# A change to a kernel

A Trainium2 kernel in Tile. Each change is traced through the code before it is run; then its result is given, and at the end why.

## The inputs

From the reference program:

~~~python
kernel_name = 'mk_prb_d2_jaxref_r8_2dc23b'
~~~

The reference program's inputs, by name, type and shape:

~~~text
L0_attn_x: float32 [4, 1024, 128]
L0_attn_Wq: float32 [128, 128]
L0_attn_bq: float32 [128]
L0_attn_Wkv: float32 [16, 128]
L0_attn_bkv: float32 [16]
L0_attn_Wo: float32 [128, 128]
L0_attn_bo: float32 [128]
L0_ffn_q_w: float32 [1024, 128]
L0_ffn_k_w: float32 [1024, 128]
L0_ffn_v_w: float32 [64, 128, 128]
L0_ffn_o_w: float32 [64, 128, 128]
L0_ffn_sel_v_w: float32 [64, 128]
L0_ffn_sel_o_w: float32 [64, 128]
L0_ffn_route_scale: float32 [1]
L1_attn_Wq: float32 [128, 128]
L1_attn_bq: float32 [128]
L1_attn_Wk: float32 [128, 128]
L1_attn_bk: float32 [128]
L1_attn_Wv: float32 [128, 128]
L1_attn_bv: float32 [128]
L1_attn_Wo: float32 [128, 128]
L1_attn_bo: float32 [128]
L1_attn_proj: float32 [16, 64, 8]
L1_ffn_gate_w: float32 [128, 8]
L1_ffn_gate_b: float32 [8]
L1_ffn_w1: float32 [8, 128, 512]
L1_ffn_b1: float32 [8, 512]
L1_ffn_w2: float32 [8, 512, 128]
L1_ffn_b2: float32 [8, 128]
L1_ffn_ws1: float32 [128, 512]
L1_ffn_bs1: float32 [512]
L1_ffn_ws2: float32 [512, 128]
L1_ffn_bs2: float32 [128]
~~~

## The kernel

This version passes the check below. Parts that the changes do not touch are left out, as marked.

~~~python
from contextlib import ExitStack
import concourse.bass as bass
import concourse.tile as tile
from concourse import bass_isa, mybir
from concourse.bass import ds, ts
from concourse.masks import make_identity, make_upper_triangular
from concourse._compat import with_exitstack
F32 = mybir.dt.float32
I32 = mybir.dt.int32
BF16 = mybir.dt.bfloat16
AF = mybir.ActivationFunctionType
ALU = mybir.AluOpType
AX = mybir.AxisListType
PSUM = bass.MemoryType.PSUM
P = 128
B, T, D = 4, 1024, 128
NT = T // P
EPS_LN = 1e-5
NH, HD = 16, 8
NG = NH // 4
NPART = 3
NPAIR = NPART * NPART * HD
NSTACK = NPAIR + NPART
SCALING = HD ** -0.5
SH, SE = 8, 8
SSCALE = P ** -0.5
FJ = 64
FNORM = HD ** -0.25
FRATIO = FJ ** -0.5
EPS_FEAT, EPS_DEN = 1e-4, 1e-2
ME, MH = 8, 512
MHC = MH // P
TC = 512
MB = 256
SLOTS = B * T
NBLK = 2 * SLOTS // MB + ME - 1
PER = SLOTS // MB
ROW = D + 2
def bcast(ap, n):
    ap = ap.unsqueeze(len(ap.shape))
    return ap.to_broadcast(list(ap.shape[:-1]) + [n])
@with_exitstack
def two_layers(ctx: ExitStack, tc: tile.TileContext, a: dict, out: bass.AP):
    nc = tc.nc
    const = ctx.enter_context(tc.tile_pool(name="const", bufs=1))
    banks = ctx.enter_context(tc.tile_pool(name="banks", bufs=8, space=PSUM))
    rt = ctx.enter_context(tc.tile_pool(name="rt", bufs=1))
    ctx.enter_context(tc.manual_schedule(engines={mybir.EngineType.PE}))
    def small(name):
        return banks.tile([P, 512], F32, tag="small", name=name)
    accum = small
    def fixed(shape, name):
        return const.tile(shape, F32, tag=name, name=name)
    x = [fixed([P, NT, D], f"x{b}") for b in range(B)]
    def load_x(b):
        nc.sync.dma_start(x[b], a["x"][b].rearrange("(n p) d -> p n d", p=P))
    load_x(0)
    ident = fixed([P, P], "ident")
    make_identity(nc, ident)
    identb = const.tile([P, P], BF16, tag="identb", name="identb")
    nc.vector.tensor_copy(identb, ident)
    eps_ln = fixed([P, 1], "eps_ln")
    nc.gpsimd.memset(eps_ln, EPS_LN)
    first = fixed([P, SE], "first")
    for e in range(SE):
        nc.gpsimd.memset(first[:, e : e + 1], float(SE - e))
    sel = fixed([P, 2 * SH * SE], "sel")
    nc.sync.dma_start(sel[:, 0 : SH * SE], a["sel_vT"])
    nc.sync.dma_start(sel[:, SH * SE :], a["sel_oT"])
    rs = fixed([P, 1], "rs")
    nc.sync.dma_start(rs, a["route_scale"].unsqueeze(0).to_broadcast([P, 1]))
    wq0 = fixed([P, D], "wq0")
    nc.sync.dma_start(wq0, a["Wq0T"])
    bq0 = fixed([P, 1], "bq0")
    for g in range(NG):
        nc.sync.dma_start(
            bq0[ts(g, 4 * HD), :], a["bq0"][:, :, g].rearrange("i d -> (i d)").unsqueeze(1)
        )
    wk0 = fixed([P, NSTACK], "wk0")
    nc.gpsimd.memset(wk0[:, NPAIR:], 0.0)
    nc.sync.dma_start(
        wk0[:, 0:NPAIR].rearrange("e (r d) -> e r d", d=HD),
        a["Wkv0T"][:, 0:HD].unsqueeze(1).to_broadcast([P, NPAIR // HD, HD]),
    )
    bk0 = fixed([NSTACK, 1], "bk0")
    nc.gpsimd.memset(bk0, 1.0)
    keep = fixed([NSTACK, 2], "keep")
    nc.gpsimd.memset(keep, 0.0)
    minus1 = fixed([P, HD], "minus1")
    nc.gpsimd.memset(minus1, -1.0)
    for i in range(NPART):
        for j in range(NPART):
            r = 24 * i + HD * j
            nc.sync.dma_start(bk0[r : r + HD, :], a["bkv0"][0:HD].unsqueeze(1))
            for k in range(j):
                nc.sync.dma_start(keep[r : r + HD, k : k + 1], minus1[0:HD, 0:1])
    wv0 = fixed([P, HD], "wv0")
    nc.sync.dma_start(wv0, a["Wkv0T"][:, HD : 2 * HD])
    bv0 = fixed([P, HD], "bv0")
    nc.sync.dma_start(bv0, a["bkv0"][HD : 2 * HD].unsqueeze(0).to_broadcast([P, HD]))
    wo0 = fixed([P, D], "wo0")
    nc.sync.dma_start(wo0, a["Wo0T"])
    bo0 = fixed([P, D], "bo0")
    nc.sync.dma_start(bo0, a["bo0"].unsqueeze(0).to_broadcast([P, D]))
    xnT = [fixed([P, T], f"xnT{b}") for b in range(B)]
    gw = fixed([P, ME], "gw")
    gb = fixed([P, ME], "gb")
    NB = ME + 2
    comb = fixed([P, B, NT, NB], "comb")
    nc.gpsimd.memset(comb[:, :, :, ME:NB], 1.0)
    share = fixed([P, 2, B, NT], "share")
    before_me = fixed([P, P], "before_me")
    make_upper_triangular(nc, before_me, 1.0, diag=False)
    all_ones = fixed([P, P], "all_ones")
    nc.gpsimd.memset(all_ones, 1.0)
    begin = fixed([P, ME], "begin")
    nc.vector.tensor_scalar(begin, first, -float(SLOTS), float(SLOTS * SE), ALU.mult, ALU.add)
    filled = fixed([P, ME], "filled")
    nc.vector.tensor_copy(filled, begin)
    hbm = ctx.enter_context(tc.tile_pool(name="hbm", bufs=1, space=bass.MemoryType.DRAM))
    sorted_x = hbm.tile([ME * SLOTS + MB, ROW], F32, tag="sorted_x", name="sorted_x")
    sums = [hbm.tile([B * T + P, D], F32, tag=f"sum{q}", name=f"sum{q}") for q in range(2)]
    token = const.tile([P, B * NT + 1], I32, tag="token", name="token")
    nc.gpsimd.iota(token, pattern=[[P, B * NT + 1]], base=0, channel_multiplier=1)
    moments = {}
    def layernorm(layer, b, pool):
        mv = rt.tile([P, NT, 2], F32, tag="mv", name=f"mv{layer}_{b}")
        for n in range(NT):
            st = pool.tile([P, 6], F32, tag="st", name=f"st{layer}_{b}_{n}", bufs=2)
            nc.vector.bn_stats(st, x[b][:, n, :])
            nc.vector.bn_aggr(mv[:, n, :], st)
            if n % 2:
                yield
        rstd = rt.tile([P, NT], F32, tag="rstd", name=f"rstd{layer}_{b}")
        nc.scalar.activation(rstd, mv[:, :, 1], AF.Sqrt, bias=eps_ln)
        nc.vector.reciprocal(rstd, rstd)
        moments[b] = mv, rstd
        for q in range(NT // 4):
            xn = pool.tile([P, 4, D], F32, tag="xn", name=f"xn{layer}_{b}_{q}")
            for c in range(4):
                n = 4 * q + c
                nc.vector.tensor_scalar(
                    xn[:, c, :], x[b][:, n, :], mv[:, n, 0:1], rstd[:, n : n + 1],
                    ALU.subtract, ALU.mult,
                )
            yield
            pt = small(f"lnT{layer}_{b}_{q}")
            for c in range(4):
                nc.tensor.transpose(pt[:, ts(c, P)], xn[:, c, :], ident)
            nc.scalar.copy(xnT[b][:, ts(q, 512)], pt)
            yield
    def top_two(pool, v, groups, low, name, found, ohs=(None, None)):
        def new(n, shape):
            return pool.tile(shape, F32, tag="top_" + n, name=f"{name}_{n}")
        full = [P, groups, SE]
        fb = first.unsqueeze(1).to_broadcast(full)
        for k in range(2):
            m = new(f"m{k}", [P, groups])
            oh = new(f"oh{k}", full) if ohs[k] is None else ohs[k]
            r = new("r", [P, groups])
            nc.vector.tensor_reduce(m, v, axis=AX.X, op=ALU.max)
            nc.vector.tensor_tensor(oh, v, bcast(m, SE), ALU.is_equal)
            nc.vector.tensor_tensor(oh, oh, fb, ALU.mult)
            nc.vector.tensor_reduce(r, oh, axis=AX.X, op=ALU.max)
            nc.vector.tensor_tensor(oh, oh, bcast(r, SE), ALU.is_equal)
            if k == 0:
                nc.vector.scalar_tensor_tensor(v, oh, low, v, ALU.mult, ALU.add)
            found += [m, oh]
            yield
    def weigh(dst, oh0, w0, oh1, w1):
        nc.gpsimd.tensor_tensor(oh0, oh0, bcast(w0, SE), ALU.mult)
        nc.gpsimd.tensor_tensor(oh1, oh1, bcast(w1, SE), ALU.mult)
        nc.gpsimd.tensor_tensor(dst, oh0, oh1, ALU.add)
    def router(b):
        pl = small(f"router{b}")
        for n in range(NT):
            nc.tensor.matmul(
                pl[:, ts(n, ME)], lhsT=xnT[b][:, ts(n, P)], rhs=gw, start=True, stop=True
            )
        lg = rt.tile([P, NT, ME], F32, tag="lg", name=f"lg{b}")
        nc.vector.tensor_tensor(
            lg, pl[:, 0 : NT * ME].rearrange("p (n e) -> p n e", e=ME),
            gb.unsqueeze(1).to_broadcast([P, NT, ME]), ALU.add,
        )
        found = []
        yield from top_two(rt, lg, NT, -1e30, f"r{b}", found)
        m0, oh0, m1, oh1 = found
        mask = rt.tile([P, NT, ME], F32, tag="mask", name=f"mask{b}")
        nc.vector.tensor_tensor(mask, oh0, oh1, ALU.add)
        yield
        pc = small(f"before{b}")
        for k, m in enumerate((before_me, all_ones)):
            nc.tensor.matmul(
                pc[:, ts(k, NT * ME)], lhsT=m, rhs=mask.rearrange("p n e -> p (n e)"),
                start=True, stop=True,
            )
        pcv = pc[:, 0 : 2 * NT * ME].rearrange("p (k n e) -> p k n e", k=2, n=NT)
        for n in range(NT):
            nc.vector.tensor_tensor(mask[:, n, :], pcv[:, 0, n, :], filled, ALU.add)
            nc.vector.tensor_tensor(filled, pcv[:, 1, n, :], filled, ALU.add)
        slot = rt.tile([P, 2, NT], F32, tag="slot", name=f"slot{b}")
        for k, oh in enumerate((oh0, oh1)):
            to = rt.tile([P, NT, ME], F32, tag="to", name=f"to{b}_{k}")
            nc.vector.tensor_tensor(to, oh, mask, ALU.mult)
            nc.vector.tensor_reduce(slot[:, k, :], to, axis=AX.X, op=ALU.add)
        at_slot = rt.tile([P, 2, NT], I32, tag="at_slot", name=f"at_slot{b}")
        nc.vector.tensor_copy(at_slot, slot)
        ex = rt.tile([P, NT], F32, tag="ex", name=f"ex{b}")
        nc.vector.tensor_tensor(ex, m1, m0, ALU.subtract)
        nc.scalar.activation(ex, ex, AF.Exp)
        nc.vector.tensor_scalar(m0, ex, 1.0, None, ALU.add)
        nc.vector.reciprocal(share[:, 0, b, :], m0)
        nc.vector.tensor_tensor(share[:, 1, b, :], ex, share[:, 0, b, :], ALU.mult)
        weigh(comb[:, b, :, 0:ME], oh0, share[:, 0, b, :], oh1, share[:, 1, b, :])
        yield
        mv, rstd = moments[b]
        for n in range(NT):
            for k in range(2):
                xn = rt.tile([P, ROW], F32, tag="xslot", name=f"xslot{b}_{n}_{k}", bufs=2)
                nc.vector.tensor_scalar(
                    xn[:, 0:D], x[b][:, n, :], mv[:, n, 0:1], rstd[:, n : n + 1],
                    ALU.subtract, ALU.mult,
                )
                i = b * NT + n
                nc.gpsimd.tensor_copy(xn[:, D : D + 1].bitcast(I32), token[:, i : i + 1])
                nc.gpsimd.tensor_copy(xn[:, D + 1 : ROW], share[:, k, b, n : n + 1])
                nc.gpsimd.indirect_dma_start(
                    out=sorted_x[:, :],
                    out_offset=bass.IndirectOffsetOnAxis(ap=at_slot[:, k, n : n + 1], axis=0),
                    in_=xn[:, :], in_offset=None,
                )
            if n % 2:
                yield
    with ExitStack() as l0:
        pre = l0.enter_context(tc.tile_pool(name="pre0", bufs=1))
        wst = l0.enter_context(tc.tile_pool(name="wst", bufs=2))
        sw = l0.enter_context(tc.tile_pool(name="sw", bufs=2))
        at = l0.enter_context(tc.tile_pool(name="at", bufs=2))
        dram = l0.enter_context(tc.tile_pool(name="dram", bufs=2, space=bass.MemoryType.DRAM))
        def switch_gates(b):
            pr = sw.tile([P, NT, 2 * SH * SE], F32, tag="ps", name=f"pr{b}")
# ... lines 242 to 257 left out
            gates[b] = pre.tile([P, NT, 2 * SH * SE], F32, tag="gates", name=f"gates{b}", bufs=2)
            to = gates[b].rearrange("p n (g e) -> p (n g) e", e=SE)
            oh1 = sw.tile([P, SE, P], F32, tag="gs", name=f"g_oh1{b}", bufs=3)
# ... lines 261 to 263 left out
            den = pre.tile([P, ng], F32, tag="den", name=f"den{b}")
# ... lines 265 to 277 left out
        def mqa_prepare(b):
            qf = at.tile([P, T], F32, tag="f0", name=f"qf0_{b}", bufs=1)
# ... lines 280 to 288 left out
            qd = dram.tile([NPART, P, T], BF16, tag="qd0", name=f"qd0_{b}")
            for i in range(NPART):
                if i > 0:
                    nc.vector.tensor_tensor(qf, qf, qp, ALU.subtract)
                qp = at.tile([P, T], BF16, tag="qp0", name=f"qp0_{b}_{i}")
# ... lines 294 to 296 left out
            kf = at.tile([P, T], F32, tag="f0", name=f"kf0_{b}", bufs=1)[0:NSTACK, :]
            ks = at.tile([NSTACK, T], BF16, tag="ks0", name=f"ks0_{b}")
# ... lines 299 to 314 left out
            va = at.tile([P, NT, 32], F32, tag="va0", name=f"va0_{b}")
# ... lines 316 to 326 left out
            ob = at.tile([64, NH, NH, HD], F32, tag="ob0", name=f"ob0_{b}", bufs=1)
# ... lines 328 to 330 left out
        def mqa_load(b, g):
            qd = state[b][0]
            qs = at.tile([NSTACK, 4, T], BF16, tag="qs0", name=f"qs0_{b}_{g}", bufs=3)
            for i in range(NPART):
                for j in range(NPART):
                    r = 24 * i + HD * j
                    nc.sync.dma_start(
                        qs[r : r + HD],
                        qd[i, ts(g, 4 * HD), :].rearrange("(h d) t -> d h t", d=HD),
                    )
            queries[b, g] = qs
        def mqa_maxima(b, g):
            ks = state[b][1]
            qs = queries[b, g]
            nm = at.tile([P, 4, NT], F32, tag="nm0", name=f"nm0_{b}_{g}")
            halves = at.tile([P, 4, NT, 2], F32, tag="nmh0", name=f"nmh0_{b}_{g}")
# ... lines 347 to 361 left out
            nmp = at.tile([P, NT, NPART, 4], BF16, tag="nmp0", name=f"nmp0_{b}_{g}")
# ... lines 363 to 369 left out
            nmT = at.tile([NPART * 4, T], BF16, tag="nmT0", name=f"nmT0_{b}_{g}", bufs=1)
# ... lines 371 to 381 left out
        def mqa_values(b, g):
            _, ks, va, ob = state[b]
            qs = queries.pop((b, g))
            yield
            for c in range(2):
                ov = accum(f"ov{b}_{g}_{c}")
                ready = []
                def weigh_values():
                    for kt, pTs in ready:
                        for i, pT in enumerate(pTs):
                            nc.tensor.matmul(
                                ov[32 * i : 32 * i + 32, :], lhsT=va[:, kt, :], rhs=pT,
                                start=(kt == 0), stop=(kt == NT - 1),
                            )
                    ready.clear()
                for kt in range(NT):
                    pTs = []
                    for i in range(4):
# ... lines 400 to 404 left out
                        pT = at.tile(
# ... lines 406 to 416 left out
                os_ = at.tile([P, 512], F32, tag="os0", name=f"os0_{b}_{g}_{c}", bufs=1)
# ... lines 418 to 423 left out
                rc = at.tile([P, 4, 4], F32, tag="rc0", name=f"rc0_{b}_{g}_{c}")
                nc.vector.reciprocal(rc, pv[:, :, :, HD])
                for s in range(2):
                    rows = slice(64 * s, 64 * s + 64)
                    to = ob[:, ts(g, 4), ts(c, 8), :].rearrange("u i (k s) d -> u s k i d", s=2)
                    nc.vector.tensor_tensor(
                        to[:, s], pv[rows, :, :, 0:HD], bcast(rc[rows], HD), ALU.mult
                    )
        def mqa_out(b):
            ob = state.pop(b)[3]
            yield
            aT = at.tile([P, 64, NH], F32, tag="f0", name=f"aT0_{b}", bufs=1)
# ... lines 436 to 448 left out
            for q in range(2):
                po = small(f"o0p{b}_{q}")
                for c in range(4):
                    nc.tensor.matmul(
                        po[:, ts(c, P)], lhsT=aTf[:, ts(4 * q + c, P)], rhs=wo0,
                        start=True, stop=True,
                    )
                xs = x[b][:, ts(q, 4), :].rearrange("p n d -> p (n d)")
                nc.vector.tensor_tensor(xs, xs, po, ALU.add)
                yield
            if b == 0:
                nc.sync.dma_start(gw, a["gate_w"])
                nc.sync.dma_start(gb, a["gate_b"].unsqueeze(0).to_broadcast([P, ME]))
                empty = sw.tile([P, SE, P], F32, tag="gs", name="empty", bufs=3)
                empty = empty.rearrange("p e d -> p (e d)")[:, 0:ROW]
                nc.gpsimd.memset(empty, 0.0)
                for to in sums:
                    n = B * NT + 1
                    nc.sync.dma_start(
                        to.rearrange("(n p) d -> p n d", p=P),
                        empty[:, 0:D].unsqueeze(1).to_broadcast([P, n, D]),
                    )
                full = sw.tile([P, SE, P], F32, tag="gs", name="nobody", bufs=3)
                nobody = full.rearrange("p e d -> p (e d)")[:, 0:ROW]
                nc.gpsimd.memset(nobody, 0.0)
                nc.gpsimd.tensor_copy(
                    nobody[:, D : D + 1].bitcast(I32), token[:, B * NT : B * NT + 1]
                )
                n = (ME * SLOTS + MB) // P
                nc.sync.dma_start(
                    sorted_x.rearrange("(n p) d -> p n d", p=P),
                    nobody.unsqueeze(1).to_broadcast([P, n, ROW]),
                )
            yield from layernorm(1, b, pre)
            yield from router(b)
        def first_attention():
            groups = [(b, g) for b in range(B) for g in range(NG)]
            for r in range(len(groups) + 1):
                sub = []
                if r > 1 and groups[r - 2][1] == NG - 1:
                    sub.append(mqa_out(groups[r - 2][0]))
                if r > 0:
                    sub.append(mqa_values(*groups[r - 1]))
                if r < len(groups):
                    b, g = groups[r]
                    if g == NG - 1 and b + 1 < B:
                        while b + 1 not in rows:
                            yield
                        sub.append(mqa_prepare(b + 1))
                    elif g < NG - 1:
                        mqa_load(b, g + 1)
                    sub.append(mqa_maxima(b, g))
                while sub:
                    for it in list(sub):
                        if next(it, sub) is sub:
                            sub.remove(it)
                    yield
            yield from mqa_out(B - 1)
        gates = {}
        qkm = pre.tile([P, SH, P], F32, tag="qkm", name="qkm")
        unit = {}
        def switch_load(u):
            b, h = divmod(u, SH)
            vw = wst.tile([P, SE, P], F32, tag="vw", name=f"vw{u}")
            ow = wst.tile([P, SE, P], F32, tag="ow", name=f"ow{u}")
            if b == 0:
                qk = wst.tile([P, 2, P], F32, tag="qk", name=f"qk{u}")
                nc.sync.dma_start(qk[:, 0, :], a["q_wT"][:, ts(h, P)])
                nc.sync.dma_start(qk[:, 1, :], a["k_wT"][:, ts(h, P)])
                unit[u, "qk"] = qk
            nc.sync.dma_start(vw, a["v_w"][ts(h, SE)].rearrange("e d p -> d e p"))
            nc.sync.dma_start(ow, a["o_w"][ts(h, SE)].rearrange("e p d -> p e d"))
            unit[u, "w"] = vw.rearrange("d e p -> d (e p)"), ow.rearrange("p e d -> p (e d)")
        def switch_scores(u):
            if (u, "qk") not in unit:
                return
            qk = unit.pop((u, "qk"))
            pt = small(f"qkT{u}")
            for j in range(2):
                nc.tensor.transpose(pt[:, ts(j, P)], qk[:, j, :], ident)
            qkT = sw.tile([P, 512], F32, tag="cTs", name=f"qkT{u}")
# ... lines 530 to 534 left out
            )
            nc.vector.tensor_scalar(qkm[:, u, :], pa[:, 0:P], SSCALE, None, ALU.mult)
        def switch_queries(u):
            b, h = divmod(u, SH)
            qT = sw.tile([P, T], F32, tag="qTs", name=f"qTs{u}")
            for c in range(2):
                ps = small(f"qks{u}_{c}")
                nc.tensor.matmul(
                    ps, lhsT=qkm[:, h, :], rhs=xnT[b][:, ts(c, 512)], start=True, stop=True
                )
                nc.scalar.copy(qT[:, ts(c, 512)], ps)
            unit[u, "q"] = qT
        def add_experts(g):
            nc.gpsimd.tensor_tensor(g[:, 0:4, :], g[:, 0:4, :], g[:, 4:8, :], ALU.add)
            nc.gpsimd.tensor_tensor(g[:, 0:2, :], g[:, 0:2, :], g[:, 2:4, :], ALU.add)
        def switch_values(u, n):
            b, h = divmod(u, SH)
            if n == 0:
                unit[u, "v"] = sw.tile([P, NT, P], F32, tag="vs", name=f"vs{u}")
            v = unit[u, "v"]
            g = sw.tile([P, SE, P], F32, tag="gs", name=f"gv{u}_{n}", bufs=3)
            for c in range(2):
# ... lines 557 to 561 left out
                nc.vector.tensor_tensor(
                    g[:, ts(c, 4), :], pv.rearrange("p (e c) -> p e c", e=4),
                    bcast(gates[b][:, n, ds(h * SE + 4 * c, 4)], P), ALU.mult,
                )
            add_experts(g)
            nc.gpsimd.tensor_tensor(v[:, n, :], g[:, 0, :], g[:, 1, :], ALU.add)
        def switch_softmax(u, n):
            b, h = divmod(u, SH)
            qT = unit[u, "q"]
            p = sw.tile([P, T], F32, tag="ps", name=f"ps{u}_{n}")
# ... lines 572 to 577 left out
            nm = sw.tile([P, 1], F32, tag="nms", name=f"nms{u}_{n}")
            nc.vector.tensor_reduce(nm, p, axis=AX.X, op=ALU.max, negate=True)
            sm = sw.tile([P, 1], F32, tag="sms", name=f"sms{u}_{n}", bufs=2 * NT)
            nc.scalar.activation(p, p, AF.Exp, bias=nm, accum_out=sm)
            unit[u, "p", n], unit[u, "sum", n] = p, sm
        def switch_transpose(u, n):
            qg, qt = divmod(n, 4)
            if qt == 0:
                unit[u, "pT", qg] = sw.tile(
                    [P, NT, 512], F32, tag="pTs", name=f"pTs{u}_{qg}", bufs=1
                )
            p, pT = unit.pop((u, "p", n)), unit[u, "pT", qg]
            for k4 in range(2):
                pt = small(f"pTp{u}_{n}_{k4}")
# ... lines 592 to 595 left out
                if k4 == 0:
                    nc.vector.tensor_copy(dst, src)
                else:
                    nc.scalar.copy(dst, src)
        def switch_context(u, qg):
            pT, v = unit.pop((u, "pT", qg)), unit[u, "v"]
            cp = accum(f"cp{u}_{qg}")
            for kt in range(NT):
                nc.tensor.matmul(
                    cp, lhsT=v[:, kt, :], rhs=pT[:, kt, :],
                    start=(kt == 0), stop=(kt == NT - 1),
                )
            cT = sw.tile([P, 512], F32, tag="cTs", name=f"cTs{u}_{qg}")
            nc.scalar.copy(cT, cp)
            unit[u, "c", qg] = cT
        def switch_output(u, n):
            b, h = divmod(u, SH)
            qg, qt = divmod(n, 4)
            cT, sm = unit[u, "c", qg], unit.pop((u, "sum", n))
            nc.vector.reciprocal(sm, sm)
            go = sw.tile([P, SE], F32, tag="go", name=f"go{u}_{n}")
            nc.vector.tensor_scalar(
                go, gates[b][:, n, ds((SH + h) * SE, SE)], sm, None, ALU.mult
            )
            g = sw.tile([P, SE, P], F32, tag="gs", name=f"g_o{u}_{n}", bufs=3)
# ... lines 621 to 633 left out
        U = SH * B
        weights = (3.2, 2.2, 2.2, 1.8, 3.2, 2.2, 2.2, 1.8)
        steps0 = (NG * B + 1) * 38
        PACE = [w * steps0 / ((U - 0.5) * sum(weights)) for w in weights]
        LATER = {5: (4,), 6: (5,), 7: (6, 7)}
        VALUES = {1: (0,), 2: (1,), 3: (2, 3), **LATER}
        def run(it):
            for _ in it:
                pass
        def row_ahead(b):
            yield from layernorm(0, b, pre)
            rows.add(b)
            yield from switch_gates(b)
        rows = set()
        switch_load(0)
        run(layernorm(0, 0, pre))
        gates_0 = switch_gates(0)
        run(switch_scores(0))
        switch_queries(0)
        prepared = mqa_prepare(0)
        next(prepared)
        for b in range(1, B):
            load_x(b)
        steps = first_attention()
        credit = 0.0
        aside = None
        for u in range(U + 1):
            b, h = divmod(u, SH)
            for n in range(NT):
                def attend(share):
                    nonlocal credit
                    credit += share * PACE[n]
                    while credit >= 1.0:
                        credit -= 1.0
                        if next(steps, steps) is steps:
                            credit = -1e9
                if u == 0 and n < 4:
                    next(gates_0, None)
                    next(gates_0, None)
                    next(prepared, None)
                    next(prepared, None)
                    if n == 3:
                        run(gates_0)
                        run(prepared)
                if u == 0 and n == 0:
                    switch_load(1)
                elif n == 5 and u + 2 < U and u > 0 or u == 0 and n == 7:
                    switch_load(u + 2 if u else 2)
                if u < U:
                    switch_softmax(u, n)
                if u > 0 or n >= 4:
                    attend(0.4)
                if n > 0 and u < U:
                    switch_transpose(u, n - 1)
                elif n == 0 and u > 0:
                    switch_transpose(u - 1, NT - 1)
                if u > 0 and 1 <= n <= 3:
                    switch_output(u - 1, n + 3)
                    if n == 3:
                        switch_output(u - 1, NT - 1)
                elif u < U and n >= 5:
                    switch_output(u, n - 5)
                    if n == 7:
                        switch_output(u, 3)
                if u > 0 or n >= 4:
                    attend(0.3)
                if h == SH - 3 and n == 0 and b + 1 < B:
                    aside = row_ahead(b + 1)
                if aside is not None and next(aside, aside) is aside:
                    aside = None
                if u == 0:
                    if n == 3:
                        for i in range(NT):
                            switch_values(0, i)
                if u + 1 < U:
                    for i in ({4: range(4), **LATER} if u == 0 else VALUES).get(n, ()):
                        switch_values(u + 1, i)
                if n == 4 and u < U:
                    switch_context(u, 0)
                elif n == 0 and u > 0:
                    switch_context(u - 1, 1)
                if n == 5 and u + 1 < U:
                    scores = switch_scores(u + 1)
                if n in (5, 6) and u + 1 < U:
                    next(scores, None)
                if n == 7 and u + 1 < U:
                    switch_queries(u + 1)
                if u > 0 or n >= 4:
                    attend(0.3)
        run(steps)
    ctx.enter_context(
        tc.manual_schedule(engines={mybir.EngineType.PE, mybir.EngineType.SP})
    )
    fw = ctx.enter_context(tc.tile_pool(name="fw", bufs=1))
    fa = ctx.enter_context(tc.tile_pool(name="fa", bufs=1))
    ff = ctx.enter_context(tc.tile_pool(name="ff", bufs=2))
    nd = ctx.enter_context(tc.tile_pool(name="nd", bufs=2, space=bass.MemoryType.DRAM))
    def late(shape, name):
        return fw.tile(shape, F32, tag=name, name=name)
    w1a, bqk1 = {}, {}
    for n, bn in (("Wk1T", "bk1"), ("Wq1T", "bq1"), ("Wv1T", None)):
        w1a[n] = late([P, D], n)
        nc.sync.dma_start(w1a[n], a[n])
        if bn:
            bqk1[bn] = late([P, 1], bn)
            nc.sync.dma_start(bqk1[bn], a[bn].unsqueeze(1))
    bd = late([P, 4, FJ], "bd")
    nc.gpsimd.memset(bd, 0.0)
    for h in range(NH):
        queue = (nc.sync, nc.scalar)[h % 2]
        queue.dma_start(bd[HD * h : HD * (h + 1), h % 4, :], a["projT"][h])
    bdf = bd.rearrange("p h j -> p (h j)")
    b1 = late([P, ME + 1, MHC], "b1")
    nc.sync.dma_start(b1[:, 0:ME, :], a["b1T"])
    nc.sync.dma_start(b1[:, ME, :], a["bs1T"])
    ws1, ws2 = late([P, MH], "ws1"), late([P, MHC, D], "ws2")
    nc.sync.dma_start(ws1, a["ws1"])
    nc.sync.dma_start(ws2, a["ws2"].rearrange("(c p) d -> p c d", p=P))
    bv1 = late([P, D], "bv1")
    nc.sync.dma_start(bv1, a["bv1"].unsqueeze(0).to_broadcast([P, D]))
    hsum = late([P, NH], "hsum")
    nc.vector.tensor_reduce(
        hsum, ident.rearrange("p (h d) -> p h d", d=HD), axis=AX.X, op=ALU.add
    )
    nc.vector.tensor_scalar(hsum, hsum, 0.5, None, ALU.mult)
    ones = late([P, 2], "ones")
    nc.gpsimd.memset(ones, 1.0)
    bias2 = late([NB, D], "bias2")
    nc.sync.dma_start(bias2[0:ME, :], a["b2"])
    nc.sync.dma_start(bias2[ME : ME + 1, :], a["bs2"].unsqueeze(0))
    nc.sync.dma_start(bias2[ME + 1 : ME + 2, :], a["bo1"].unsqueeze(0))
    own = late([P, 2], "own")
    nc.gpsimd.memset(own, 0.0)
# ... lines 767 to 777 left out
    count = fw.tile([P, NBLK + 1], I32, tag="count", name="count")
    nc.gpsimd.iota(count, pattern=[[1, NBLK + 1]], base=0, channel_multiplier=0)
    num = late([P, NBLK + 1], "num")
    nc.vector.tensor_copy(num, count)
    def brief(k, n, m, name):
        t = fw.tile([P, 512], F32, tag=f"brief{k}", name=name)
        return t[:, 0 : n * m].rearrange("p (n m) -> p n m", m=m)
    nb = late([P, ME], "nb")
    nc.vector.tensor_tensor(nb, filled, begin, ALU.subtract)
    nc.vector.tensor_scalar(nb, nb, 1.0 / MB, None, ALU.mult)
    more = brief(0, ME, PER, "more")
    nc.vector.tensor_tensor(
        more, bcast(nb, PER), num[:, 0:PER].unsqueeze(1).to_broadcast([P, ME, PER]), ALU.is_gt
    )
    nc.vector.tensor_reduce(nb, more, axis=AX.X, op=ALU.add)
    upto = late([P, ME], "upto")
    nc.vector.tensor_copy(upto, nb)
    for e in range(1, ME):
        nc.vector.tensor_tensor(
            upto[:, e : e + 1], upto[:, e : e + 1], upto[:, e - 1 : e], ALU.add
        )
    past = brief(0, NBLK, ME, "past")
    full = [P, NBLK, ME]
    nc.vector.tensor_tensor(
        past, bcast(num[:, 0:NBLK], ME), upto.unsqueeze(1).to_broadcast(full), ALU.is_ge
    )
    of = late([P, 2, NBLK], "of")
# ... lines 805 to 813 left out
    block = fw.tile([P, 2, NBLK], I32, tag="block", name="block")
# ... lines 815 to 818 left out
    full = [P, NBLK, ME]
# ... lines 820 to 827 left out
    def project(b, n, wn, bn):
        dT = fa.tile([P, T], F32, tag=n + "T1", name=f"{n}T1_{b}", bufs=2 if n == "q" else 1)
        sq = fa.tile([P, T], F32, tag="sq1", name=f"{n}sq1_{b}")
# ... lines 831 to 840 left out
    def features(dT, r, name):
        dd = [small(f"dd{name}_{s}") for s in range(4)]
        for m in range(2):
            for s in range(4):
                rows = slice(32 * s, 32 * s + 32)
                nc.tensor.matmul(
                    dd[s][:, ts(m, 256)], lhsT=dT[rows, ts(2 * r + m, P)], rhs=bdf[rows, :],
                    start=True, stop=True,
                )
        return [d.rearrange("p (m h j) -> p m h j", m=2, h=4) for d in dd]
    def exps(dd, m, name):
        E = fa.tile([P, 2, 4, 4, FJ], F32, tag="E", name=name, bufs=7)
        for s in range(4):
            nc.vector.tensor_tensor(E[:, :, s], dd[s], bcast(m[:, :, s, :], FJ), ALU.subtract)
        Ef = E.rearrange("p m s h j -> p (m s h j)")
        nc.scalar.activation(Ef, Ef, AF.Exp)
        return E
# ... lines 858 to 860 left out
    def favor_keys(b):
# ... lines 862 to 881 left out
        dg = fa.tile([P, 2, NT, 4, 4], F32, tag="dg1", name=f"dg1_{b}", bufs=2)
        def diag(k, sq):
            dps = small(f"dg{b}_{k}")
            for n in range(NT):
                nc.tensor.matmul(
                    dps[:, ts(n, NH)], lhsT=sq[:, ts(n, P)], rhs=hsum, start=True, stop=True
                )
            nc.vector.tensor_copy(dg[:, k].rearrange("p n s h -> p (n s h)"), dps[:, 0:P])
# ... lines 890 to 901 left out
        sv = fa.tile([P, 2], F32, tag="sv", name=f"sv{b}")
        nc.vector.tensor_scalar(sv, vsum[:, 0:2], EPS_FEAT, None, ALU.mult)
        yield
        mk = fa.tile([P, NT, 4, 4], F32, tag="mk", name=f"mk{b}")
# ... lines 906 to 913 left out
        mx = fa.tile([P, 4, 4], F32, tag="mx", name=f"mx{b}")
# ... lines 915 to 917 left out
        stab = fa.tile([P, 4, 4], F32, tag="stab", name=f"stab{b}")
# ... lines 919 to 943 left out
        kvT = fa.tile([P, 2, 2, FJ], F32, tag="kvT", name=f"kvT{b}")
# ... lines 945 to 951 left out
        ks = fa.tile([P, 2], F32, tag="ks1", name=f"ks1_{b}", bufs=2)
        nc.vector.tensor_reduce(ks, kvT, axis=AX.XY, op=ALU.add)
# ... lines 954 to 961 left out
        kv = fa.tile([P, 2, 4, 32], F32, tag="kv", name=f"kvs{b}", bufs=2)
        nc.vector.tensor_copy(kv.rearrange("p c s d -> p (c s d)"), pt[:, 0 : 2 * P])
        favors[b] = qT, dg, kv, ks
    def favor_queries(b):
        qT, dg, kv, ks = favors.pop(b)
        qE, qfT = [], {}
        def ask(r):
            dd = features(qT, r, f"q{b}_{r}")
            mq = fa.tile([P, 2, 4, 4], F32, tag="mq", name=f"mq{b}_{r}", bufs=2)
            for s in range(4):
                nc.vector.tensor_reduce(mq[:, :, s, :], dd[s], axis=AX.X, op=ALU.max)
            nc.vector.tensor_tensor(mq, mq, dg[:, 1, ts(r, 2)], ALU.add)
            qE.append(exps(dd, mq, f"qE{b}_{r}"))
        def turn(r):
            q, half = divmod(r, 2)
            if half == 0:
                qfT[q] = fa.tile([P, 4, 2, 512], F32, tag="qfT", name=f"qfT{b}_{q}")
            for m in range(2):
                for s2 in range(2):
                    pt = small(f"qt{b}_{r}_{m}_{s2}")
                    for k in range(4):
                        s, c = 2 * s2 + k // 2, k % 2
                        nc.tensor.transpose(
                            pt[:, ts(k, P)],
                            qE[r][:, m, s, ts(c, 2), :].rearrange("p h j -> p (h j)"), ident,
                        )
                    dst = qfT[q][:, ts(s2, 2), :, ds(256 * half + P * m, P)]
                    src = pt.rearrange("p (s c q) -> p s c q", s=2, c=2)
                    if s2 == 0:
                        nc.vector.tensor_copy(dst, src)
                    else:
                        nc.scalar.copy(dst, src)
        oT, o, oTT = {}, {}, {}
        def outputs(q):
            oT[q] = fa.tile([P, 2, 512], F32, tag="oTf", name=f"oTf{b}_{q}")
# ... lines 997 to 1007 left out
        def normalise(q):
            o[q] = fa.tile([P, 4, 2, 4, 2, HD], F32, tag="o1", name=f"o1_{b}_{q}")
            nr = fa.tile([P, 2, 16, 2], F32, tag="nr", name=f"nr{b}_{q}")
# ... lines 1011 to 1028 left out
        def turn_back(q):
            pt = small(f"oT1p{b}_{q}")
            og = o[q].rearrange("p n c s r d -> p n (c s r d)")
            for n in range(4):
                nc.tensor.transpose(pt[:, ts(n, P)], og[:, n, :], ident)
            oTT[q] = fa.tile([P, 4, P], F32, tag="oT1", name=f"oT1_{b}_{q}")
            nc.scalar.copy(oTT[q].rearrange("p n d -> p (n d)"), pt)
        def add(q):
            pw = small(f"o1w{b}_{q}")
            for n in range(4):
                nc.tensor.matmul(
                    pw[:, ts(n, P)], lhsT=oTT[q][:, n, :], rhs=wo1, start=True, stop=True
                )
            xs = x[b][:, ts(q, 4), :].rearrange("p n d -> p (n d)")
            nc.vector.tensor_tensor(xs, xs, pw, ALU.add)
# ... lines 1044 to 1078 left out
    def shared():
        hTs, accs = {}, {}
        def second(t):
            pc = small(f"cT{t}")
            b, q = divmod(t, T // TC)
            for c in range(4):
                nc.tensor.matmul(
# ... lines 1086 to 1088 left out
            cT = ff.tile([NB, TC], F32, tag="cT", name=f"cTs{t}", bufs=1)
            nc.vector.tensor_copy(cT, pc[0:NB, :])
            py = small(f"py{t}")
            hT = hTs.pop(t)
            for c in range(MHC):
                nc.tensor.matmul(
                    py, lhsT=ws2[:, c, :], rhs=hT[:, c, :], start=(c == 0), stop=False
                )
            nc.tensor.matmul(py, lhsT=bias2, rhs=cT, start=False, stop=True)
            accs[t] = ff.tile([P, TC], F32, tag="acc", name=f"acc{t}", bufs=1)
            nc.scalar.copy(accs[t], py)
        def third(t):
            b, q = divmod(t, T // TC)
            acc = accs.pop(t)
            pt = small(f"yT{t}")
            for n in range(4):
                nc.tensor.transpose(pt[:, ts(n, P)], acc[:, ts(n, P)], ident)
            xs = x[b][:, ts(q, 4), :].rearrange("p n d -> p (n d)")
            nc.vector.tensor_tensor(xs, xs, pt, ALU.add)
        for t in range(B * T // TC + 1):
            if t < B * T // TC:
                b, q = divmod(t, T // TC)
                hT = hTs[t] = ff.tile([P, MHC, TC], F32, tag="hT", name=f"hT{t}", bufs=1)
                for c in range(MHC):
                    ph = small(f"ph{t}_{c}")
                    nc.tensor.matmul(
                        ph, lhsT=ws1[:, ts(c, P)], rhs=xnT[b][:, ts(q, TC)],
                        start=True, stop=True,
                    )
                    nc.scalar.activation(hT[:, c, :], ph, AF.Gelu, bias=b1[:, ME, c : c + 1])
            if t > 0:
                third(t - 1)
            yield
            if t < B * T // TC:
                second(t)
                yield
    def experts():
        rows_of = sorted_x.rearrange("(k q p) d -> k p q d", q=MB // P, p=P)
        loaded, turned, hidden = {}, {}, {}
        def load(j):
            at = nc.sync.value_load(block[0:1, 1, j : j + 1], min_val=0, max_val=ME * PER)
            e = nc.sync.value_load(block[0:1, 0, j : j + 1], min_val=0, max_val=ME - 1)
            xg = ff.tile([P, MB // P, ROW], F32, tag="xg", name=f"xg{j}", bufs=4)
            nc.sync.dma_start(xg, rows_of[ds(at, 1)].rearrange("o p q d -> p (o q) d"))
            w1 = ff.tile([P, MH], F32, tag="w1", name=f"w1_{j}", bufs=3)
            nc.sync.dma_start(w1, a["w1"][ds(e, 1)].rearrange("o d m -> d (o m)"))
            w2 = ff.tile([P, MHC, D], F32, tag="w2", name=f"w2_{j}", bufs=3)
            nc.sync.dma_start(w2, a["w2"][ds(e, 1)].rearrange("o (c p) d -> p (o c) d", p=P))
            loaded[j] = xg, w1, w2
        def turn(j):
            pt = small(f"xgT{j}")
            for q in range(MB // P):
                nc.tensor.transpose(pt[:, ts(q, P)], loaded[j][0][:, q, 0:D], ident)
            turned[j] = ff.tile([P, MB], F32, tag="xgT", name=f"xgT{j}")
            nc.vector.tensor_copy(turned[j], pt[:, 0:MB])
        def one(j):
            w1, xT = loaded[j][1], turned.pop(j)
            hT = hidden[j] = ff.tile([P, MHC, MB], F32, tag="hb", name=f"hb{j}")
            for c2 in range(MHC // 2):
                ph = small(f"pb{j}_{c2}")
                for k in range(2):
                    nc.tensor.matmul(
                        ph[:, ts(k, MB)], lhsT=w1[:, ts(2 * c2 + k, P)], rhs=xT,
                        start=True, stop=True,
                    )
                for k in range(2):
                    c = 2 * c2 + k
                    nc.scalar.activation(
                        hT[:, c, :], ph[:, ts(k, MB)], AF.Gelu, bias=b1s[:, j, c : c + 1]
                    )
        def two(j):
            xg, _, w2 = loaded.pop(j)
            hT = hidden.pop(j)
            py = small(f"pe{j}")
            for q in range(MB // P):
                for c in range(MHC):
                    nc.tensor.matmul(
                        py[:, ts(q, D)], lhsT=hT[:, c, ts(q, P)], rhs=w2[:, c, :],
                        start=(c == 0), stop=(c == MHC - 1),
                    )
            yb = ff.tile([P, MB // P, D], F32, tag="yb", name=f"yb{j}")
            for q in range(MB // P):
                nc.vector.tensor_scalar(
                    yb[:, q, :], py[:, ts(q, D)], xg[:, q, D + 1 : ROW], None, ALU.mult
                )
                nc.gpsimd.indirect_dma_start(
                    out=sums[q][:, :],
                    out_offset=bass.IndirectOffsetOnAxis(
                        ap=xg[:, q, D : D + 1].bitcast(I32), axis=0
                    ),
                    in_=yb[:, q, :], in_offset=None, compute_op=ALU.add,
                )
        for j in range(NBLK + 3):
            if j < NBLK:
                load(j)
            if 0 <= j - 1 < NBLK:
                turn(j - 1)
            if 0 <= j - 2 < NBLK:
                one(j - 2)
                yield
            if 0 <= j - 3 < NBLK:
                two(j - 3)
                yield
    def run(*its):
        its = list(its)
        while its:
            for it in list(its):
                if next(it, its) is its:
                    its.remove(it)
                yield
    def fill():
        yield from shared()
        yield from experts()
    filler = fill()
    due = 0.0
    for k, (rows_now, rate) in enumerate((
        ((0,), 0.84), ((0, 1), 0.45), ((1, 2), 0.45), ((2, 3), 0.45), ((3,), 1.2),
    )):
        its = [favor_queries(rows_now[0])] if k else [favor_keys(0)]
        its += [favor_keys(b) for b in rows_now[1:]]
        for _ in run(*its):
            due += rate
            while due >= 1.0:
                due -= 1.0
                next(filler, None)
    for _ in filler:
        pass
    for b in range(B):
        for q in range(T // TC):
            xs = x[b][:, ts(q, 4), :]
            for to in sums:
                y = ff.tile([P, MH], F32, tag="w1", name=f"y{b}_{q}", bufs=3)
                y = y.rearrange("p (n d) -> p n d", d=D)
                rows = to[ds(b * T + q * TC, TC), :]
                nc.sync.dma_start(y, rows.rearrange("(n p) d -> p n d", p=P))
                nc.vector.tensor_tensor(xs, xs, y, ALU.add)
            nc.sync.dma_start(out[b, ts(q, TC), :].rearrange("(n p) d -> p n d", p=P), xs)
def _layout(i):
    L0, F0, L1, F1 = "L0_attn_", "L0_ffn_", "L1_attn_", "L1_ffn_"
    return {
        "x": i[L0 + "x"],
        "Wq0T": i[L0 + "Wq"].T,
        "bq0": i[L0 + "bq"].reshape(NG, 4, HD).transpose(1, 2, 0),
        "Wkv0T": i[L0 + "Wkv"].T,
        "bkv0": i[L0 + "bkv"],
        "Wo0T": i[L0 + "Wo"].T,
        "bo0": i[L0 + "bo"],
        "q_wT": i[F0 + "q_w"].T,
        "k_wT": i[F0 + "k_w"].T,
        "v_w": i[F0 + "v_w"],
        "o_w": i[F0 + "o_w"],
        "sel_vT": i[F0 + "sel_v_w"].T,
        "sel_oT": i[F0 + "sel_o_w"].T,
        "route_scale": i[F0 + "route_scale"],
        "Wq1T": i[L1 + "Wq"].T,
        "bq1": i[L1 + "bq"],
        "Wk1T": i[L1 + "Wk"].T,
        "bk1": i[L1 + "bk"],
        "Wv1T": i[L1 + "Wv"].T,
        "bv1": i[L1 + "bv"],
        "Wo1T": i[L1 + "Wo"].T,
        "bo1": i[L1 + "bo"],
        "projT": i[L1 + "proj"].transpose(0, 2, 1),
        "gate_w": i[F1 + "gate_w"],
        "gate_b": i[F1 + "gate_b"],
        "w1": i[F1 + "w1"],
        "b1T": i[F1 + "b1"].reshape(ME, MHC, P).transpose(2, 0, 1),
        "w2": i[F1 + "w2"],
        "b2": i[F1 + "b2"],
        "ws1": i[F1 + "ws1"],
        "bs1T": i[F1 + "bs1"].reshape(MHC, P).T,
        "ws2": i[F1 + "ws2"],
        "bs2": i[F1 + "bs2"],
    }
def kernel(**inputs):
# ... lines 1264 to 1268 left out
    for name, v in _layout({k: _np.asarray(v) for k, v in inputs.items()}).items():
        v = _np.ascontiguousarray(v)
        arrays[f"in_{name}_dram"] = v
        args[name] = nc.dram_tensor(
            f"in_{name}_dram", v.shape, mybir.dt.from_np(v.dtype), kind="ExternalInput"
        ).ap()
    out = nc.dram_tensor("out_0_dram", (B, T, D), F32, kind="ExternalOutput").ap()
    with tile.TileContext(nc) as tc:
# ... lines 1277 to 1280 left out
~~~

## The check

Each version is built for the chip and then run in the instruction-level simulator with its race detector on. The run must end, and the outputs must be finite and agree with the reference within bounds. A version can fail by a data race, a semaphore race, a deadlock, NaN or inf, wrong values, a read of memory that it has not written, or a refusal by the build. The simulator fills memory that was never written with NaN and refuses most reads of bytes that still belong to an earlier tile. Tile gives a tile its slot at its first write; tiles of one tag take their slots in the order in which the code first writes them, while other ready work may be reordered; a deadlock over slots is found when the kernel is built. The race detector takes semaphore waits and drains, with what follows from them, as order. Queue order serves between TensorE's matmuls and transposes, except in the row-tile case below; on another engine it does not order a compute instruction's write after an earlier compute instruction's read, whatever the distance. It also counts as data races, when nothing orders them, two engines on one PSUM bank and 32-partition quadrant, reads included; two matmuls from different row tiles of one tiling mode into one bank and quadrant; and two Pool instructions in which different Q7 cores both read or both write the same 16 partitions, the cores being counted from each operand's start partition. A wait on an engine's compute instruction covers its earlier compute instructions. Most reads of SBUF or PSUM bytes last written under another tensor's name are refused, padding included.

## Change 1, to the kernel above

~~~diff
--- before.py
+++ after.py
@@ -118,10 +118,31 @@
     filled = fixed([P, ME], "filled")
     nc.vector.tensor_copy(filled, begin)
     hbm = ctx.enter_context(tc.tile_pool(name="hbm", bufs=1, space=bass.MemoryType.DRAM))
-    sorted_x = hbm.tile([ME * SLOTS + MB, ROW], F32, tag="sorted_x", name="sorted_x")
+    NSLOT = ME * SLOTS + 2 * P
+    sorted_x = hbm.tile([NSLOT, ROW], F32, tag="sorted_x", name="sorted_x")
     sums = [hbm.tile([B * T + P, D], F32, tag=f"sum{q}", name=f"sum{q}") for q in range(2)]
     token = const.tile([P, B * NT + 1], I32, tag="token", name="token")
     nc.gpsimd.iota(token, pattern=[[P, B * NT + 1]], base=0, channel_multiplier=1)
+    nobody = fixed([P, 2, ROW], "nobody")
+    nc.gpsimd.memset(nobody, 0.0)
+    number = const.tile([P, 2], I32, tag="number", name="number")
+    nc.gpsimd.iota(number, pattern=[[1, 2]], base=B * T, channel_multiplier=2)
+    nc.vector.tensor_scalar(
+        nobody[:, :, D].bitcast(I32), number, B * T + P - 1, None, ALU.bitwise_and
+    )
+    def clear():
+        for to, full, n in (
+            (sorted_x.rearrange("(n p k) d -> p n (k d)", p=P, k=2),
+             nobody.rearrange("p k d -> p (k d)"), NSLOT // (2 * P)),
+            (sums[0].rearrange("(n p) d -> p n d", p=P), nobody[:, 0, 0:D], B * NT + 1),
+            (sums[1].rearrange("(n p) d -> p n d", p=P), nobody[:, 0, 0:D], B * NT + 1),
+        ):
+            for k in range(0, n, 8):
+                m = min(8, n - k)
+                nc.sync.dma_start(
+                    to[:, k : k + m], full.unsqueeze(1).to_broadcast([P, m, full.shape[-1]])
+                )
+                yield
     moments = {}
     def layernorm(layer, b, pool):
         mv = rt.tile([P, NT, 2], F32, tag="mv", name=f"mv{layer}_{b}")
@@ -459,26 +480,6 @@
             if b == 0:
                 nc.sync.dma_start(gw, a["gate_w"])
                 nc.sync.dma_start(gb, a["gate_b"].unsqueeze(0).to_broadcast([P, ME]))
-                empty = sw.tile([P, SE, P], F32, tag="gs", name="empty", bufs=3)
-                empty = empty.rearrange("p e d -> p (e d)")[:, 0:ROW]
-                nc.gpsimd.memset(empty, 0.0)
-                for to in sums:
-                    n = B * NT + 1
-                    nc.sync.dma_start(
-                        to.rearrange("(n p) d -> p n d", p=P),
-                        empty[:, 0:D].unsqueeze(1).to_broadcast([P, n, D]),
-                    )
-                full = sw.tile([P, SE, P], F32, tag="gs", name="nobody", bufs=3)
-                nobody = full.rearrange("p e d -> p (e d)")[:, 0:ROW]
-                nc.gpsimd.memset(nobody, 0.0)
-                nc.gpsimd.tensor_copy(
-                    nobody[:, D : D + 1].bitcast(I32), token[:, B * NT : B * NT + 1]
-                )
-                n = (ME * SLOTS + MB) // P
-                nc.sync.dma_start(
-                    sorted_x.rearrange("(n p) d -> p n d", p=P),
-                    nobody.unsqueeze(1).to_broadcast([P, n, ROW]),
-                )
             yield from layernorm(1, b, pre)
             yield from router(b)
         def first_attention():
@@ -655,6 +656,7 @@
         for b in range(1, B):
             load_x(b)
         steps = first_attention()
+        cleared = clear()
         credit = 0.0
         aside = None
         for u in range(U + 1):
@@ -718,6 +720,8 @@
                     next(scores, None)
                 if n == 7 and u + 1 < U:
                     switch_queries(u + 1)
+                if n % 2 == 0 and u > 0:
+                    next(cleared, None)
                 if u > 0 or n >= 4:
                     attend(0.3)
         run(steps)
@@ -1124,25 +1128,30 @@
                 yield
     def experts():
         rows_of = sorted_x.rearrange("(k q p) d -> k p q d", q=MB // P, p=P)
-        loaded, turned, hidden = {}, {}, {}
+        loaded, seconds, turned, hidden, whose = {}, {}, {}, {}, {}
         def load(j):
             at = nc.sync.value_load(block[0:1, 1, j : j + 1], min_val=0, max_val=ME * PER)
+            xg = ff.tile([P, MB // P, ROW], F32, tag="xg", name=f"xg{j}", bufs=3)
+            nc.sync.dma_start(xg, rows_of[ds(at, 1)].rearrange("o p q d -> p (o q) d"))
             e = nc.sync.value_load(block[0:1, 0, j : j + 1], min_val=0, max_val=ME - 1)
-            xg = ff.tile([P, MB // P, ROW], F32, tag="xg", name=f"xg{j}", bufs=4)
-            nc.sync.dma_start(xg, rows_of[ds(at, 1)].rearrange("o p q d -> p (o q) d"))
             w1 = ff.tile([P, MH], F32, tag="w1", name=f"w1_{j}", bufs=3)
             nc.sync.dma_start(w1, a["w1"][ds(e, 1)].rearrange("o d m -> d (o m)"))
+            loaded[j] = xg, w1
+        def load_second(j):
+            e = nc.sync.value_load(block[0:1, 0, j : j + 1], min_val=0, max_val=ME - 1)
             w2 = ff.tile([P, MHC, D], F32, tag="w2", name=f"w2_{j}", bufs=3)
             nc.sync.dma_start(w2, a["w2"][ds(e, 1)].rearrange("o (c p) d -> p (o c) d", p=P))
-            loaded[j] = xg, w1, w2
+            seconds[j] = w2
         def turn(j):
             pt = small(f"xgT{j}")
             for q in range(MB // P):
                 nc.tensor.transpose(pt[:, ts(q, P)], loaded[j][0][:, q, 0:D], ident)
             turned[j] = ff.tile([P, MB], F32, tag="xgT", name=f"xgT{j}")
             nc.vector.tensor_copy(turned[j], pt[:, 0:MB])
+            whose[j] = ff.tile([P, MB // P, 2], F32, tag="whose", name=f"whose{j}", bufs=6)
+            nc.gpsimd.tensor_copy(whose[j], loaded[j][0][:, :, D:ROW])
         def one(j):
-            w1, xT = loaded[j][1], turned.pop(j)
+            w1, xT = loaded.pop(j)[1], turned.pop(j)
             hT = hidden[j] = ff.tile([P, MHC, MB], F32, tag="hb", name=f"hb{j}")
             for c2 in range(MHC // 2):
                 ph = small(f"pb{j}_{c2}")
@@ -1157,8 +1166,7 @@
                         hT[:, c, :], ph[:, ts(k, MB)], AF.Gelu, bias=b1s[:, j, c : c + 1]
                     )
         def two(j):
-            xg, _, w2 = loaded.pop(j)
-            hT = hidden.pop(j)
+            w2, hT, to = seconds.pop(j), hidden.pop(j), whose.pop(j)
             py = small(f"pe{j}")
             for q in range(MB // P):
                 for c in range(MHC):
@@ -1166,15 +1174,15 @@
                         py[:, ts(q, D)], lhsT=hT[:, c, ts(q, P)], rhs=w2[:, c, :],
                         start=(c == 0), stop=(c == MHC - 1),
                     )
-            yb = ff.tile([P, MB // P, D], F32, tag="yb", name=f"yb{j}")
+            yb = ff.tile([P, MB // P, D], F32, tag="yb", name=f"yb{j}", bufs=3)
             for q in range(MB // P):
                 nc.vector.tensor_scalar(
-                    yb[:, q, :], py[:, ts(q, D)], xg[:, q, D + 1 : ROW], None, ALU.mult
+                    yb[:, q, :], py[:, ts(q, D)], to[:, q, 1:2], None, ALU.mult
                 )
                 nc.gpsimd.indirect_dma_start(
                     out=sums[q][:, :],
                     out_offset=bass.IndirectOffsetOnAxis(
-                        ap=xg[:, q, D : D + 1].bitcast(I32), axis=0
+                        ap=to[:, q, 0:1].bitcast(I32), axis=0
                     ),
                     in_=yb[:, q, :], in_offset=None, compute_op=ALU.add,
                 )
@@ -1183,6 +1191,8 @@
                 load(j)
             if 0 <= j - 1 < NBLK:
                 turn(j - 1)
+            if 0 <= j - 1 < NBLK:
+                load_second(j - 1)
             if 0 <= j - 2 < NBLK:
                 one(j - 2)
                 yield
@@ -1213,16 +1223,24 @@
                 next(filler, None)
     for _ in filler:
         pass
-    for b in range(B):
-        for q in range(T // TC):
-            xs = x[b][:, ts(q, 4), :]
-            for to in sums:
-                y = ff.tile([P, MH], F32, tag="w1", name=f"y{b}_{q}", bufs=3)
-                y = y.rearrange("p (n d) -> p n d", d=D)
-                rows = to[ds(b * T + q * TC, TC), :]
-                nc.sync.dma_start(y, rows.rearrange("(n p) d -> p n d", p=P))
-                nc.vector.tensor_tensor(xs, xs, y, ALU.add)
-            nc.sync.dma_start(out[b, ts(q, TC), :].rearrange("(n p) d -> p n d", p=P), xs)
+    parts = [(b, q) for b in range(B) for q in range(T // TC)]
+    terms = {}
+    for k, (b, q) in enumerate(parts):
+        if k % 2 == 0:
+            y = fa.tile([P, 2, 4, 4, FJ], F32, tag="E", name=f"y{k}", bufs=7)
+            y = y.rearrange("p a b c d -> p (a b c d)").rearrange(
+                "p (k n d) -> p k n d", k=4, d=D
+            )
+        for m, to in enumerate(sums):
+            rows = to[ds(b * T + q * TC, TC), :]
+            terms[k, m] = y[:, 2 * (k % 2) + m]
+            nc.sync.dma_start(terms[k, m], rows.rearrange("(n p) d -> p n d", p=P))
+    for k, (b, q) in enumerate(parts):
+        xs = x[b][:, ts(q, 4), :]
+        for m in range(2):
+            nc.vector.tensor_tensor(xs, xs, terms[k, m], ALU.add)
+        queue = nc.scalar if k % 2 else nc.sync
+        queue.dma_start(out[b, ts(q, TC), :].rearrange("(n p) d -> p n d", p=P), xs)
 def _layout(i):
     L0, F0, L1, F1 = "L0_attn_", "L0_ffn_", "L1_attn_", "L1_ffn_"
     return {
~~~

### Trace

**Step 1. The diff, hunk by hunk.**
- Setup: `NSLOT = ME * SLOTS + 2 * P` replaces the size of `sorted_x`. New const tiles are `nobody` [P,2,130] F32 (1040 B) and `number` [P,2] I32 (8 B). New generator `clear()` issues DMAs on `nc.sync`.
- `mqa_out`: the `empty` and `nobody` tiles of tag `gs` and their three large DMAs go.
- Main loop: `cleared = clear()`, with `next(cleared, None)` at even n for u > 0.
- `experts`: `xg` bufs 4 to 3, `w2` moved to `load_second`, new `whose` [P,2,2] with bufs=6, `loaded` popped in `one`, `yb` bufs 2 to 3.
- Tail: `y` comes from `fa` tag `E`; all loads precede the adds; output DMAs alternate SP and ACT.

**Step 2. Sizes of `clear`.** NSLOT = 8·4096 + 256 = 33024, equal to the old `ME * SLOTS + MB`. 33024 / 256 = 129, so k runs 0, 8, …, 128: 17 pieces, the last with m = 1. A piece writes rows 256n + 2p + k from a 260-element row, and `full.shape[-1]` is 260. Each of `sums` has n = 33, covering 4224 rows = B·T + P, in 5 pieces (last m = 1). Total: 27 DMAs. Every row is written.

**Step 3. Are the dummy tokens right?** `iota(number, pattern=[[1, 2]], base=B * T, channel_multiplier=2)` gives 4096 + 2p + k, from 4096 to 4351. The mask is 4223 = 0x107F. Bit 12 stays, bit 7 drops, and the result is 4096 + (2p + k) mod 128. Row 2p + k of a 256-row block thus names 4096 + (row mod 128). `rows_of` reads row q·128 + p into partition p, so each q sees 4096 + p: unique in one scatter, at most 4223, inside 4224 rows. The former code gave the same numbers.

**Step 4. Is the masking instruction legal?** It is a VectorE op on int32, SBUF to SBUF, with shapes [P,2] on both sides. The Trainium skill's scalar operand section says that bit-vector mode passes stream bits raw and takes an immediate as a raw 32-bit pattern. The code passes the Python integer 4223. How the builder encodes it for a bitwise op is not printed; an int for an int32 tensor is the natural form. This stays a small residual risk. The memset of `nobody` precedes the partial overwrite, and Tile orders the two by the tracked overlap.

**Step 5. Is clearing traced before the first scatter?** Tile's dependencies follow trace order, so a clear traced after a scatter would erase tokens. Calls come at n = 0, 2, 4, 6 from u = 1: 24 by the end of u = 6, and numbers 25, 26, 27 at u = 7, n = 0, 2, 4. The first scatter is in `router(0)`, inside `mqa_out(0)`, which is appended at r = 5. Round 3 has g = NG − 1 and holds at `while b + 1 not in rows: yield`. `row_ahead(1)` is created at u = 5, n = 0; `layernorm` yields 4 + 8/4·2 = 8 times, and the ninth `next` adds the row, at u = 6, n = 0. So round 3 starts at the earliest there.

**Step 6. Distance from there.** PACE sums to 646·18.8/(31.5·18.8) ≈ 20.5 steps per u. From u = 6, n = 0 to u = 7, n = 4 about 32 steps pass. Rounds 3 and 4 plus the out, layernorm and router yields of round 5 must fit first. The constant 38 per round gives 76 for two rounds; the yields of `mqa_values` and `mqa_maxima` are partly left out. In round 5 alone there are 1 + 2 printed yields of `mqa_out`, 8 of the layernorm and 5 of the router before the first scatter, about 16. Failure would need rounds 3 and 4 to take about 16 steps together, far below the pacing constant. The clears are therefore traced first.

**Step 7. Ordering at run time.** The scatter names `out=sorted_x[:, :]`, overlapping all 17 pieces, so it waits for each piece's completion. The accumulating DMAs name `sums[q][:, :]` and depend on the five clears of that tensor. The removed block carried waits on its own `gs` tiles, and none remains needed.

**Step 8. `xg` with three slots.** `load(j)` takes the slot of `xg[j-3]`. Its readers are the transposes and the Pool copy of `turn(j-3)`, traced in iteration j − 2. `two` no longer touches `xg`. SP's manual order waits on earlier-traced work only. First trips: load(0); load(1), turn(0), load_second(0); load(2), turn(1), load_second(1), one(0). No cycle.

**Step 9. Other slots.** `w1[j]` needs `one(j-3)`, traced in iteration j − 1. `w2` for i = j − 1 needs `two(j-4)`, traced in iteration j − 1. `whose[i]` needs `two(i-6)`, traced in iteration i − 3, while `turn(i)` runs in i + 1. `yb` has one more slot. Last trips: j = 39 performs turn(38), load_second(38), one(37), two(36); j = 41 performs two(38). Every dictionary key exists when popped.

**Step 10. Does `whose` keep the token bits?** `nc.gpsimd.tensor_copy(whose[j], loaded[j][0][:, :, D:ROW])` is an F32 to F32 copy, and tokens 0 to 4223 are subnormal patterns. The Trainium skill does not say that GpSimd flushes them in a same-dtype copy; a same-dtype copy in the simulator has no arithmetic to change them. A residual doubt rests here. All cores use their own 16 partitions from start 0. The later offset reads and the VectorE scalar `to[:, q, 1:2]` are tracked reads of `whose`.

**Step 11. Tail.** `y` has 2·4·4·64 = 2048 elements = 4·4·128. Four `y` tiles (k = 0, 2, 4, 6) fit seven `E` slots. `terms[k, m]` uses quarters 0, 1, 2, 3, each written by its own DMA before being added. Each load reads `sums` after the accumulates through tracking. An ACT-issued output DMA is a plain HWDGE copy, waits on VectorE's add, and writes a disjoint part of `out`.

**Step 12. Space.** `const` grows by 1048 B plus padding. In `ff`, 1040 B go and 1024 + 96 B plus padding come. Growth is about 1.2 KiB; several tiles are in left-out lines, so no total can be formed.

**Step 13. Weighing.** No certain fault appears. The riskiest new access is the spread clearing of `sorted_x`; `while b + 1 not in rows: yield`, together with 27 calls ending at u = 7, n = 4, puts it before the scatters. Lesser risks are the integer immediate, the subnormal copy and the space. The version is expected to pass.

Verdict before the run: it passes the check (chance of passing: 83 in 100).

### Result

The version passed the check. It also gave the right result on a Trainium2 chip.

## Why change 1 passed

A near version produced NaN or inf:

~~~text
NonfiniteError: sum1_160 has 65536 nan elements, 100%
~~~

From that version to this one:

~~~diff
--- before.py
+++ after.py
@@ -721,5 +721,5 @@
                 if n == 7 and u + 1 < U:
                     switch_queries(u + 1)
-                if n in (1, 3, 6) and 0 < u < SH:
+                if n % 2 == 0 and u > 0:
                     next(cleared, None)
                 if u > 0 or n >= 4:
~~~

`clear()` is a generator with 17 pieces for `sorted_x` and 5 for each of the two `sums`, 27 in all. Each `next(cleared, None)` issues one. The easiest break was too few calls. `if n % 2 == 0 and u > 0:` offers 4 calls per u, so 24 are issued by the end of u = 6 and the last three at u = 7, n = 0, 2, 4.

The near version has `if n in (1, 3, 6) and 0 < u < SH`: 3 calls for each u from 1 to 7, or 21. Those cover all of `sorted_x` and rows 0 to 4095 of `sums[0]`. The last piece of `sums[0]` and all five of `sums[1]` are never issued. The experts then accumulate onto unwritten DRAM, which the simulator holds as NaN. The message names `sum1` with 65536 nan elements, which is 512 · 128, likely the first tail load of `to[ds(b * T + q * TC, TC), :]`.

Order also holds. The scatter in `router` needs only the 17 `sorted_x` pieces, the last at u = 5, n = 0, while round 3 of `first_attention` is held until u = 6, n = 0. The deciding rule comes from the code (the count of yields) and from the checker's NaN fill shown in the message.

The trace in hindsight. The forecast was right. Steps 2 and 5 decided it: 27 pieces, all issued by u = 7, n = 4.

Step 6: "5 of the router" is false. Two yields in `top_two`, one after `mask` and one after `weigh` make 4, so the printed sum is 15, not "about 16". Its "about 32 steps" recounts to about 31.

Step 13 puts "27 calls ending at u = 7, n = 4" before the scatters. Only 17 matter to them, and they end at u = 5, n = 0, so step 6's estimate, which rested on left-out yields, was not needed.

The pass, on the chip too, settles the integer mask of step 4, the token bits of step 10 and the space of step 12.

To carry over. When one large initialising DMA is split into a generator advanced from a loop, count its yields against the calls the loop's condition allows, and check separately that each tensor's last piece is traced before that tensor's first use.
